# A change to a kernel

A Trainium2 kernel in raw Bass. Each change is traced through the code before it is run; then its result is given, and at the end why.

## The inputs

The reference program's inputs, by name, type and shape:

~~~text
x: float32 [16, 56, 256]
ctx_1024: float32 [16, 1500, 128]
mask_BxS2_bf1: bool [16, 1500]
L0_xattn_Wq: float32 [256, 2048]
L0_xattn_Wk: float32 [128, 1024]
L0_xattn_Wv: float32 [128, 1024]
L0_xattn_Wo: float32 [2048, 256]
L0_ffn_factors: float32 [8, 256, 256]
L0_ffn_bias: float32 [256]
L1_xattn_Wq: float32 [256, 2048]
L1_xattn_Wk: float32 [128, 2048]
L1_xattn_Wv: float32 [128, 2048]
L1_xattn_Wo: float32 [2048, 256]
L1_xattn_gq: float32 [128]
L1_xattn_gk: float32 [128]
L1_ffn_w_router: float32 [256, 16]
L1_ffn_we1: float32 [16, 256, 128]
L1_ffn_we3: float32 [16, 256, 128]
L1_ffn_we2: float32 [16, 128, 256]
L1_ffn_ws1: float32 [256, 512]
L1_ffn_ws3: float32 [256, 512]
L1_ffn_ws2: float32 [512, 256]
~~~

## The kernel

This version passes the check below. Parts that the changes do not touch are left out, as marked.

~~~python
# ... lines 1 to 3 stand in the diff
from concourse import mybir
F32 = mybir.dt.float32
F32R = mybir.dt.float32r
BF16 = mybir.dt.bfloat16
U8 = mybir.dt.uint8
ALU = mybir.AluOpType
ACT = mybir.ActivationFunctionType
AX = mybir.AxisListType
B, QS, D = 16, 56, 256
S, C = 1500, 128
H, HD, G0 = 16, 128, 8
KT, NT = 125, 12
QW, HALF = H * QS, H * QS // 2
TT, NTT = 112, 8
KC = D // 128
RANK, E, HS = 8, 16, 512
# ... lines 20 to 22 left out
RMS_EPS = 1e-5
MASKED = 32768.0
SCALE = float(HD) ** -0.5
# ... lines 26 to 53 stand in the diff
    dve.wait_ge(s.ln_stats, NTT)
    for j in range(NTT):
        dve.bn_aggr(m.meanvar[:, j, :], m.stats[:, j, :]).then_inc(s.ln_aggr, 1)
    dve.wait_ge(s.ln_aggr, NTT)
    dve.tensor_scalar(m.vareps[:, :], m.meanvar[:, :, 1], LN_EPS, None, ALU.add).then_inc(s.ln_var, 1)
# ... lines 59 to 61 left out
    for j in range(NTT):
        dve.tensor_scalar(m.xn[:, j, :], m.x[:, j, :], m.meanvar[:, j, 0:1], m.rstd[:, j:j + 1],
                          ALU.subtract, ALU.mult).then_inc(s.xn, 1)
# ... lines 65 to 72 left out
class Banks:
    def __init__(self, jobs, sems, count=8):
        self.jobs, self.sems, self.count = jobs, sems, count
    def number(self, n):
        return sum(j[0] == self.jobs[n][0] for j in self.jobs[:n + 1])
# ... lines 78 to 80 left out
def before_attention(nc, m, a, tag, sem):
    s = semaphores(sem, tag, LN_SEMAPHORES + ["ld_x", "ld_mask", "ld_const", "ld_w0", "ld_w1", "const", "ready", "on_act", "on_dve", "xnT",
                 "fold", "w_hi", "g_hi", "mcount"])
    jobs = [("act", "fold", i) for i in range(8)]
# ... lines 85 to 89 left out
    with ExitStack() as ctx:
        sb = lambda n, sh, dt: ctx.enter_context(nc.sbuf_tensor(f"{tag}_{n}", sh, dt))
# ... lines 92 to 102 left out
        def _(sp):
            sp.dma_start(wqT[:, :, :], a.wqT0).then_inc(s.ld_w0, 16)
            sp.dma_start(wkT0[:, :, :], a.wkT0).then_inc(s.ld_w0, 16)
            sp.dma_start(m.x[:, :, :], a.x).then_inc(s.ld_x, 16)
            sp.dma_start(wkT1[:, :, :], a.wkT1).then_inc(s.ld_w1, 16)
            sp.dma_start(wk1[:, :], a.wk1).then_inc(s.ld_w1, 16)
# ... lines 109 to 115 stand in the diff
            act.wait_ge(s.ld_w1, 32)
            act.activation(m.norm_hi[:, DVE_G * 512:], wk1[:, :], ACT.Copy).then_inc(s.w_hi, 1)
            for n, (who, kind, i) in enumerate(jobs):
                bank = bk[n % 8]
                if kind == "fold":
                    act.wait_ge(s.ready, n + 1)
                    act.activation(fold[:, 2 * i:2 * i + 2, :, :], bank[:, :], ACT.Copy, scale=SCALE).then_inc(s.on_act, 1)
                elif kind == "gram":
                    act.wait_ge(s.ready, n + 1)
                    act.activation(m.norm_hi[:, 512 * i:512 * i + 512], bank[:, :], ACT.Copy).then_inc(s.g_hi, 1)
                elif kind == "turn":
                    act.wait_ge(s.ready, n + 1)
                    act.activation(m.xnT[:, i // 2, HALF * (i % 2):HALF * (i % 2) + HALF], bank[:, 0:HALF],
                                   ACT.Copy).then_inc(s.on_act, 1)
# ... lines 130 to 135 left out
        def _(dve):
# ... lines 137 to 150 left out
            for n, (who, kind, i) in enumerate(jobs):
# ... lines 152 to 155 left out
                if kind == "gram":
                    dve.wait_ge(s.g_hi, i + 1)
                    cols = slice(512 * i, 512 * i + 512)
# ... lines 159 to 167 left out
        def _(pe):
            for n, (who, kind, i) in enumerate(jobs):
# ... lines 170 to 185 left out
                elif kind == "valid":
                    pe.wait_ge(s.mcount, 2)
                    pe.wait_ge(s.const, 1)
# ... lines 189 to 195 stand in the diff
                        last = pe.transpose(bank[:, TT * c:TT * c + TT], m.xn[:, j, 128 * (i // 2):128 * (i // 2) + 128],
                                            m.ident[0:TT, 0:TT])
                else:
                    if i == 0:
                        pe.wait_ge(s.on_act, 12)
                    h, half = i // 2, i % 2
                    for kc in range(KC):
                        last = pe.matmul(bank[:, 0:HALF], fold[:, h, kc, :], m.xnT[:, kc, HALF * half:HALF * half + HALF],
# ... lines 204 to 225 stand in the diff
        psum = lambda n, sh: ctx.enter_context(nc.psum_tensor(f"{tag}_{n}", sh, F32))
        land = sb("land", [C, S], F32)
# ... lines 228 to 235 stand in the diff
        acc = sb("acc", [KT, QW], F32)
# ... lines 237 to 243 stand in the diff
        psO = psum("psO", [128, 2, 512])
        block = ctx.enter_context(nc.Block())
        def bank_of(kind, t, half):
            return slots[:, ORDER.index((kind, t, half)) % 3, :]
        def wait_bank(pe, b, kind, t, half):
            at = ORDER.index((kind, t, half)) - 3
# ... lines 250 to 312 stand in the diff
                else:
# ... lines 314 to 360 stand in the diff
                    pool.tensor_tensor(acc[:, :], P[0][:, :], P[1][:, :], ALU.add).then_inc(s.acc, 1)
# ... lines 362 to 478 stand in the diff
                pe.wait_ge(s.acc, (NT - 1) * (b + 1))
                wait_bank(pe, b + 1, "D", 0, 0)
                out = bank_of("D", 0, 0)
                for j in range(QBLK):
# ... lines 483 to 485 left out
            def spread(b):
                pe.wait_ge(s.inv, b + 1)
                for half in range(2):
# ... lines 489 to 514 stand in the diff
                else:
# ... lines 516 to 552 stand in the diff
    s = semaphores(sem, tag, [
        "ld_land", "ld_nat0", "ld_nat1", "ctx_hi", "ctx_lo", "q_hi", "q_lo", "scores", "scaled", "probs", "pv", "acc",
        "den", "inv", "spread", "o_raw", "o_done"])
    LAG, NP = 2, 3
    with ExitStack() as ctx:
        sb = lambda n, sh, dt: ctx.enter_context(nc.sbuf_tensor(f"{tag}_{n}", sh, dt))
        psum = lambda n, sh: ctx.enter_context(nc.psum_tensor(f"{tag}_{n}", sh, F32))
        land = sb("land", [C, S], F32)
        chi = [sb(f"chi{i}", [C, S], F32R) for i in range(2)]
        clo = [sb(f"clo{i}", [C, S], F32R) for i in range(2)]
        nat = [sb(f"nat{i}", [KT, NT, C], F32) for i in range(2)]
        qhi = [sb(f"qhi{i}", [C, QW], F32R) for i in range(2)]
        qlo = [sb(f"qlo{i}", [C, QW], F32R) for i in range(2)]
        scaled = [sb(f"scaled{i}", [KT, QW], F32) for i in range(2)]
        P = [sb(f"probs{i}", [KT, QW], F32) for i in range(NP)]
        acc = sb("acc", [KT, QW], F32)
        norm_banks = psum("norm", [128, 2, 512])
        slots = psum("slots", [128, 2, 2, 512])
        psO = psum("psO", [128, 2, 512])
        block = ctx.enter_context(nc.Block())
        @block.sync
        def _(sp):
            def load_land(b):
                need(sp, s.ctx_lo, b)
                sp.dma_start(land[:, :], a.ctxT[:, bass.ds(b, 1), :]).then_inc(s.ld_land, 16)
            def load_nat(b, par):
                need(sp, s.pv, NT * (b - 1))
                sp.dma_start(nat[par][:, :, :], a.ctxN[bass.ds(b, 1), :, :, :]).then_inc((s.ld_nat0, s.ld_nat1)[par], 16)
            def body(b, par, nxt, nxt2):
                if nxt:
                    load_nat(b + 1, 1 - par)
                if nxt2:
                    load_land(b + 2)
# ... lines 586 to 590 left out
        def _(act):
            def high_parts(b, par):
                act.wait_ge(s.ld_land, 16 * (b + 1))
                need(act, s.scores, NT * (b - 1))
                act.activation(chi[par][:, :], land[:, :], ACT.Copy).then_inc(s.ctx_hi, 1)
                act.activation(qhi[par][:, :], m.qs[:, bass.ds(b, 1), :, :].rearrange("p o h q -> p (o h q)"),
                               ACT.Copy).then_inc(s.q_hi, 1)
            def exp(b, par, t):
                need(act, s.pv, NT * b + t + 1 - NP)
                if t >= NP:
                    need(act, s.acc, (NT - 1) * b + max(1, t - NP))
                else:
                    need(act, s.acc, (NT - 1) * b + t + 1 - NP)
                act.wait_ge(s.scaled, NT * b + t + 1)
                act.activation(P[t % NP][:, :], scaled[t % 2][:, :], ACT.Exp).then_inc(s.probs, 1)
            def values_out(b):
                act.wait_ge(s.pv, NT * b + NT)
                dst = m.qs[:, bass.ds(b, 1), :, :].rearrange("p o (a h) q -> p (o a) (h q)", a=2)
                act.activation(dst, psO[:, :, 0:HALF], ACT.Copy).then_inc(s.o_raw, 1)
            def body(b, par, nxt, nxt2):
# ... lines 611 to 618 stand in the diff
            high_parts(1, 1)
            for t in range(LAG):
                exp(0, 0, t)
            batches(act, body)
        @block.gpsimd
        def _(pool):
            def low_parts(b, par):
                pool.wait_ge(s.ctx_hi, b + 1)
                pool.tensor_tensor(clo[par][:, :], land[:, :], chi[par][:, :].bitcast(F32), ALU.subtract).then_inc(s.ctx_lo, 1)
            def add(b, par, t):
                pool.wait_ge(s.probs, NT * b + t + 1)
                if t == 1:
                    need(pool, s.den, b)
                    pool.tensor_tensor(acc[:, :], P[0][:, :], P[1][:, :], ALU.add).then_inc(s.acc, 1)
                else:
                    pool.wait_ge(s.acc, (NT - 1) * b + t - 1)
                    pool.tensor_tensor(acc[:, :], acc[:, :], P[t % NP][:, :], ALU.add).then_inc(s.acc, 1)
            def body(b, par, nxt, nxt2):
                for t in range(NT):
                    if t > 0:
                        add(b, par, t)
                    if t == 0 and nxt:
                        low_parts(b + 1, 1 - par)
# ... lines 642 to 644 left out
        def _(dve):
            def scale_scores(b, par, t):
                dve.wait_ge(s.scores, NT * b + t + 1)
                need(dve, s.probs, NT * b + t - 1)
                src = slots[0:KT, t % 2, :, 0:HALF].rearrange("p a (h q) -> p a h q", q=QS)
                rk = m.rk[:, bass.ds(b, 1), t, :].rearrange("p o (a h) -> p (o a) h", a=2).unsqueeze(3)
                dve.tensor_tensor(scaled[t % 2][:, :].rearrange("p (a h q) -> p a h q", a=2, q=QS), src,
                                  rk.to_broadcast([KT, 2, H // 2, QS]), ALU.mult).then_inc(s.scaled, 1)
            def query_low(b, par):
                dve.wait_ge(s.q_hi, b + 1)
                dve.tensor_tensor(qlo[par][:, :], m.qs[:, bass.ds(b, 1), :, :].rearrange("p o h q -> p (o h q)"),
                                  qhi[par][:, :].bitcast(F32), ALU.subtract).then_inc(s.q_lo, 1)
            def invert(b):
                dve.wait_ge(s.den, b + 1)
                dve.reciprocal(m.inv[0:QBLK, :], norm_banks[0:QBLK, 0, 0:TT]).then_inc(s.inv, 1)
            def normalise(b):
                dve.wait_ge(s.o_raw, b + 1)
                o = m.qs[:, bass.ds(b, 1), :, :].rearrange("p o (a h) q -> p (o a) (h q)", a=2)
                dve.wait_ge(s.spread, 2 * b + 2)
                dve.tensor_tensor(o, norm_banks[:, :, 0:HALF], o, ALU.mult).then_inc(s.o_done, 1)
# ... lines 665 to 672 stand in the diff
                        normalise(b - 1)
                    if nxt and t == 6:
                        query_low(b + 1, 1 - par)
# ... lines 676 to 682 left out
        def _(pe):
            def scores_half(b, par, t, half):
                if half == 0:
                    if t == 0:
                        pe.wait_ge(s.ctx_lo, b + 1)
                        pe.wait_ge(s.q_lo, b + 1)
                    need(pe, s.scaled, NT * b + t - 1)
                keys = slice(KT * t, KT * t + KT)
                cols = slice(HALF * half, HALF * half + HALF)
# ... lines 692 to 697 left out
            def values_half(b, par, t, half):
                if half == 0:
                    pe.wait_ge(s.probs, NT * b + t + 1)
                    if t == 0:
                        pe.wait_ge((s.ld_nat0, s.ld_nat1)[par], 8 * (b - par) + 16)
                        need(pe, s.o_raw, b)
                cols = slice(HALF * half, HALF * half + HALF)
                last = pe.matmul(psO[:, half, 0:HALF], nat[par][:, t, :], P[t % NP][:, cols], start=t == 0, stop=t == NT - 1)
                if half == 1:
                    last.then_inc(s.pv, 1)
            def sums(b):
                pe.wait_ge(s.acc, (NT - 1) * (b + 1))
                need(pe, s.o_done, b)
                for j in range(QBLK):
                    last = pe.matmul(norm_banks[:, 0, 0:TT], m.row_of[0:KT, 127 - j:255 - j], acc[:, TT * j:TT * j + TT],
                                     start=j == 0, stop=j == QBLK - 1)
                last.then_inc(s.den, 1)
            def spread(b):
# ... lines 716 to 722 stand in the diff
                start = isinstance(b, int) and b == 0
                for t in range(NT):
# ... lines 725 to 732 stand in the diff
                        values_half(b, par, t, half)
            for t in range(LAG):
# ... lines 735 to 739 left out
def between_layers(nc, m, a, tag, sem):
# ... lines 741 to 744 left out
    jobs = [("act", "vo", i) for i in range(8)]
# ... lines 746 to 751 left out
    with ExitStack() as ctx:
        sb = lambda n, sh, dt: ctx.enter_context(nc.sbuf_tensor(f"{tag}_{n}", sh, dt))
# ... lines 754 to 760 left out
        bias = sb("bias", [TT, D], F32)
# ... lines 762 to 782 left out
        def _(act):
# ... lines 784 to 801 left out
            for n in range(NQ + 3):
# ... lines 803 to 806 left out
                if 1 <= n <= NQ:
                    act.wait_ge(s.ms, n)
                    need(act, s.rinv, n - 2)
                    act.activation(std[(n - 1) % 2][:, :], bk[4 + (n - 1) % 2][:, 0:HALF], ACT.Sqrt, bias=m.eps[:, 0:1],
                                   scale=1.0 / HD).then_inc(s.std, 1)
# ... lines 812 to 919 left out
    jobs = [("act", "vo", i) for i in range(8)]
# ... lines 921 to 926 left out
        sb = lambda n, sh, dt: ctx.enter_context(nc.sbuf_tensor(f"{tag}_{n}", sh, dt))
# ... lines 928 to 967 left out
            def body(e, par, more):
                need(sp, s.w_lo, e - 1)
                sp.dma_start(we[par][:, :], a.experts[bass.ds(e, 1), :, :]).then_inc((s.ld_e0, s.ld_e1)[par], 16)
# ... lines 971 to 1000 left out
            def body(e, par, more):
                if more:
                    weights_high(e + 1, 1 - par)
                for half in range(2):
                    act.wait_ge(s.h1, 2 * e + half + 1)
                    need(act, s.hid, 2 * e + half - 1)
                    act.activation(silu[half][:, :], bk[half][:, 0:HALF], ACT.Silu).then_inc(s.silu, 1)
                    cols = slice(HALF * half, HALF * half + HALF)
                    need(act, s.y, 4 * (e - 1))
                    act.wait_ge(s.hid, 2 * e + half + 1)
                    act.activation(hhi[par][:, cols], hid[par][:, cols], ACT.Copy).then_inc(s.h_hi, 1)
# ... lines 1012 to 1016 left out
            def body(e, par, more):
                need(pool, s.y, 4 * (e - 1))
                pool.wait_ge(s.w_hi, e + 1)
                pool.tensor_tensor(wlo[par][:, :], we[par][:, :], whi[par][:, :].bitcast(F32), ALU.subtract).then_inc(s.w_lo, 1)
# ... lines 1021 to 1153 left out
def build(nc, a, out):
    with ExitStack() as ctx:
        sb = lambda n, sh, dt: ctx.enter_context(nc.sbuf_tensor(n, sh, dt))
        sem = lambda n: ctx.enter_context(nc.semaphore(n))
        m = Buffers()
        m.qs = sb("qs", [128, B, H, QS], F32)
        m.rk = sb("rk", [KT, B, NT, H], F32)
# ... lines 1161 to 1167 stand in the diff
            with ExitStack() as inner:
                add = lambda n, sh: inner.enter_context(nc.sbuf_tensor(f"{args[0]}_{n}", sh, F32))
                if run is before_attention:
# ... lines 1171 to 1188 left out
def kernel(**inputs):
# ... lines 1190 to 1202 left out
    side = lambda w: w.reshape(-1, 2, 128, 128).transpose(0, 2, 1, 3).reshape(-1, 128, 256)
    arrays = {
        "x": c(i["x"].reshape(8, 112, 256).transpose(1, 0, 2)),
        "ctxT": c(ctx.transpose(2, 0, 1)),
        "ctxN": c(ctx.reshape(16, 12, 125, 128).transpose(0, 2, 1, 3)),
# ... lines 1208 to 1214 stand in the diff
        "factors": c(i["L0_ffn_factors"].reshape(8, 2, 128, 256).transpose(2, 1, 0, 3)),
        "bias": i["L0_ffn_bias"].reshape(1, 256),
        "wq1": chunks(i["L1_xattn_Wq"]), "wkT1": heads(i["L1_xattn_Wk"], 16), "wvT1": heads(i["L1_xattn_Wv"], 16),
# ... lines 1218 to 1231 left out
~~~

## The check

Each version is built for the chip and then run in the instruction-level simulator with its race detector on. The run must end, and the outputs must be finite and agree with the reference within bounds. A version can fail by a data race, a semaphore race, a deadlock, NaN or inf, wrong values, a read of memory that it has not written, or a refusal by the build. The simulator fills memory that was never written with NaN and refuses most reads of bytes that still belong to an earlier tile.

## Change 1, to the kernel above

~~~diff
--- before.py
+++ after.py
@@ -1,3 +1,5 @@
+import collections
+import itertools
 from collections import namedtuple
 from contextlib import ExitStack
 import concourse.bass as bass
@@ -26,28 +28,37 @@
 QBLK = 8
 NG = 4
 DVE_G = 3
-STEPS = ["MMMMMM", "MMMMMMM", "MMMMMMA", "MMMMMA", "NATNTN"] + ["NNNANN"] * 5 + ["NANNAN"] * 2
-SIDE = "".join(STEPS)
-NSIDE = len(SIDE)
-STEP_AT = [sum(len(x) for x in STEPS[:t]) for t in range(NT + 1)]
-PLACES = {kind: [k for k in range(NSIDE) if SIDE[k] == kind] for kind in "MTNA"}
-SIDE_V = sum(x != "A" for x in SIDE)
-SIDE_A = SIDE.count("A")
+NPROD, LAG_N, NLOW = 4, 2, 4
+NBLK = NT * DVE_G
+Job = namedtuple("Job", "kind b i")
+STEPS = ["MNMANM", "MNMANMN"] + ["NMNAMNM"] * 4 + ["NNMANMN"] * 3 + ["NTANTNN", "NANNA", ""]
+JOBS, STEP_JOBS = [], {}
+def plan():
+    made = collections.Counter()
+    def add(kind, b):
+        JOBS.append(Job(kind, b, made[kind, b]))
+        made[kind, b] += 1
+        return len(JOBS) - 1
+    STEP_JOBS[-1, 0] = [add(kind, 0) for kind in "M" * (2 * NT) + "TT"]
+    for b in range(B):
+        for t in range(NT):
+            STEP_JOBS[b, t] = [add(kind, b + 1 if kind in "MT" else b) for kind in STEPS[t] if kind in "NA" or b + 1 < B]
+    assert all(made[kind, b] == n for b in range(B) for kind, n in zip("MTNA", (2 * NT, 2, NBLK, NT)))
+plan()
+COUNTS = {kinds: list(itertools.accumulate(job.kind in kinds for job in JOBS)) for kinds in ("A", "N", "MTN")}
+def number(n, kinds):
+    return COUNTS[kinds][n]
+def job_at(kind, b, i):
+    return JOBS.index(Job(kind, b, i))
+def last_of(b, kinds):
+    return max(n for t in range(NT) for n in STEP_JOBS.get((b, t), []) if JOBS[n].kind in kinds) if b >= 0 else 2 * NT - 1
 ORDER = [("S", 0, 0), ("S", 0, 1), ("S", 1, 0), ("S", 1, 1), ("D", 0, 0), ("E", 0, 0), ("E", 0, 1)]
 ORDER += [("S", t, half) for t in range(2, NT) for half in range(2)]
 assert len(ORDER) % 3 == 0
-NBLK = NT * DVE_G
-assert (SIDE.count("M"), SIDE.count("T"), SIDE.count("N"), SIDE_A) == (2 * NT, 2, NBLK, NT)
 def need(eng, sem, value):
     if isinstance(value, int) and value <= 0:
         return
     eng.wait_ge(sem, value)
-def side_number(k):
-    return SIDE[:k].count(SIDE[k])
-def side_done(s, batch, k):
-    if SIDE[k] == "A":
-        return s.side_act, SIDE_A * batch + SIDE[:k + 1].count("A")
-    return s.side_dve, SIDE_V * batch + sum(x != "A" for x in SIDE[:k + 1])
 def layer_norm_vector(dve, m, s):
     for j in range(NTT):
         dve.bn_stats(m.stats[:, j, :], m.x[:, j, :]).then_inc(s.ln_stats, 1)
@@ -109,7 +120,6 @@
             sp.dma_start(masku[:, :, :], a.mask_cols).then_inc(s.ld_mask, 16)
             sp.dma_start(m.ident[:, :], a.ident).then_inc(s.ld_const, 16)
             sp.dma_start(m.row_of[:, :], a.row_of).then_inc(s.ld_const, 16)
-            sp.dma_start(m.pick[:, :, :], a.pick).then_inc(s.ld_const, 16)
         @block.scalar
         def _(act):
             layer_norm_scalar(act, m, s)
@@ -189,7 +199,7 @@
                     last = pe.matmul(bank[:, 0:B], m.ones[0:KT, :], msum[:, :], start=True, stop=True)
                 elif kind == "turn":
                     if i == 0:
-                        pe.wait_ge(s.ld_const, 48)
+                        pe.wait_ge(s.ld_const, 32)
                         pe.wait_ge(s.xn, NTT)
                     for c in range(4):
                         j = 4 * (i % 2) + c
@@ -204,22 +214,17 @@
                                          start=kc == 0, stop=kc == KC - 1)
                 last.then_inc(s.ready, 1)
 def batches(eng, body):
-    body(0, 0, True, True)
-    body(1, 1, True, True)
-    with eng.Fori(1, B // 2 - 1) as i:
-        body(2 * i, 0, True, True)
-        body(2 * i + 1, 1, True, True)
-    body(B - 2, 0, True, False)
-    body(B - 1, 1, False, False)
-def tile_ahead(lag, b, par, t, nxt):
+    for b in range(B):
+        body(b, b % 2, b + 1 < B, b + 2 < B)
+def tile_ahead(lag, b, t):
     if t + lag < NT:
-        return [(b, par, t + lag)]
-    return [(b + 1, 1 - par, t + lag - NT)] if nxt else []
+        return [(b, t + lag)]
+    return [(b + 1, t + lag - NT)] if b + 1 < B else []
 def first_attention(nc, m, a, tag, sem):
     s = semaphores(sem, tag, [
         "ld_land", "ld_nat0", "ld_nat1", "ctx_hi", "ctx_lo", "q_hi", "q_lo", "nat_hi", "xq", "shift",
         "scores", "probs", "pv", "acc", "den", "inv", "spread", "o_raw", "o_done",
-        "side_pe", "side_dve", "side_act", "ksum", "rk_pre", "act_passed", "dve_passed"])
+        "side_pe", "side_dve", "side_act", "half_sum", "ksum", "rk_pre"])
     NP = 3
     with ExitStack() as ctx:
         sb = lambda n, sh, dt: ctx.enter_context(nc.sbuf_tensor(f"{tag}_{n}", sh, dt))
@@ -228,8 +233,7 @@
         chi = [sb(f"chi{i}", [C, S], F32R) for i in range(2)]
         clo = [sb(f"clo{i}", [C, S], F32R) for i in range(2)]
         nat = [sb(f"nat{i}", [KT, NT, C], F32) for i in range(2)]
-        nhi = sb("nhi", [KT, NT, C], F32R)
-        xq = sb("xq", [KT, NT, C], F32)
+        xq = sb("xq", [KT, NT, C], F32R)
         qhi = [sb(f"qhi{i}", [C, QW], F32R) for i in range(2)]
         qlo = [sb(f"qlo{i}", [C, QW], F32R) for i in range(2)]
         P = [sb(f"probs{i}", [KT, QW], F32) for i in range(NP)]
@@ -237,7 +241,7 @@
         top = sb("top", [KT, QW], F32)
         negmax = sb("negmax", [TT, QBLK], F32)
         shift = [sb(f"shift{i}", [TT, QW], F32R) for i in range(2)]
-        prod = [sb(f"prod{i}", [KT, 4, C], F32) for i in range(2)]
+        prod = [sb(f"prod{i}", [KT, 4, C], F32) for i in range(NPROD)]
         msq = sb("msq", [KT, NT, H], F32)
         side = [psum(f"side{i}", [128, 512]) for i in range(3)]
         slots = psum("slots", [128, 3, 512])
@@ -250,63 +254,66 @@
             while True:
                 if at < 0:
                     b, at = b - 1, at + len(ORDER)
-                if isinstance(b, int) and b < 0:
+                if b < 0:
                     return
                 kind, t, half = ORDER[at]
-                if kind == "S" and isinstance(b, int) and b == B:
-                    at -= 3
-                    continue
-                if kind == "S":
-                    return need(pe, s.probs, 2 * (NT * b + t) + half + 1)
-                if not (isinstance(b, int) and b == 0):
-                    return pe.wait_ge(*((s.inv, b) if kind == "D" else (s.o_done, 2 * b - 1 + half)))
+                if kind == "S" and b < B:
+                    return pe.wait_ge(s.probs, 2 * (NT * b + t) + half + 1)
+                if kind == "D" and b > 0:
+                    return pe.wait_ge(s.inv, b)
+                if kind == "E" and b > 0:
+                    return pe.wait_ge(s.o_done, 2 * b - 1 + half)
                 at -= 3
+        def side_done(eng, n):
+            if JOBS[n].kind == "A":
+                eng.wait_ge(s.side_act, number(n, "A"))
+            else:
+                eng.wait_ge(s.side_dve, number(n, "MTN"))
         @block.sync
         def _(sp):
             def load_land(b):
-                need(sp, s.ctx_lo, b)
-                sp.dma_start(land[:, :], a.ctxT[:, bass.ds(b, 1), :]).then_inc(s.ld_land, 16)
-            def load_nat(b, par):
+                need(sp, s.ctx_lo, NLOW * b)
+                sp.dma_start(land[:, :], a.ctxT[:, b, :]).then_inc(s.ld_land, 16)
+            def load_nat(b):
                 need(sp, s.pv, NT * (b - 1))
-                sp.dma_start(nat[par][:, :, :], a.ctxN[bass.ds(b, 1), :, :, :]).then_inc((s.ld_nat0, s.ld_nat1)[par], 16)
-            def body(b, par, nxt, nxt2):
-                if nxt:
-                    load_nat(b + 1, 1 - par)
-                if nxt2:
-                    load_land(b + 2)
+                need(sp, s.xq, b - 1)
+                sp.dma_start(nat[b % 2][:, :, :], a.ctxN[b, :, :, :]).then_inc((s.ld_nat0, s.ld_nat1)[b % 2], 16)
             load_land(0)
-            load_nat(0, 0)
+            load_nat(0)
             load_land(1)
-            batches(sp, body)
+            for b in range(1, B):
+                load_nat(b)
+                if b + 1 < B:
+                    load_land(b + 1)
         @block.scalar
         def _(act):
-            def high_parts(b, par):
+            def high_parts(b):
                 act.wait_ge(s.ld_land, 16 * (b + 1))
-                need(act, s.scores, 2 * NT * (b - 1))
-                act.activation(chi[par][:, :], land[:, :], ACT.Copy).then_inc(s.ctx_hi, 1)
-                act.activation(qhi[par][:, :], m.qs[:, bass.ds(b, 1), :, :].rearrange("p o h q -> p (o h q)"),
-                               ACT.Copy).then_inc(s.q_hi, 1)
-            def nat_high(b, par):
-                act.wait_ge((s.ld_nat0, s.ld_nat1)[par], 8 * (b - par) + 16)
-                need(act, s.xq, b)
-                act.activation(nhi[:, :, :], nat[par][:, :, :], ACT.Copy).then_inc(s.nat_hi, 1)
-            def norms(b, par, k):
-                t = side_number(k)
-                act.wait_ge(s.side_pe, NSIDE * b + k + 1)
+                if b >= 2:
+                    act.wait_ge(s.scores, 2 * NT * (b - 1))
+                    act.wait_ge(s.side_pe, last_of(b - 2, "NA") + 1)
+                act.activation(chi[b % 2][:, :], land[:, :], ACT.Copy).then_inc(s.ctx_hi, 1)
+                act.activation(qhi[b % 2][:, :], m.qs[:, b, :, :].rearrange("p h q -> p (h q)"), ACT.Copy).then_inc(s.q_hi, 1)
+            def nat_high(b):
+                act.wait_ge((s.ld_nat0, s.ld_nat1)[b % 2], 16 * (b // 2) + 16)
+                if b > 0:
+                    act.wait_ge(s.side_dve, number(last_of(b - 1, "N"), "MTN"))
+                act.activation(xq[:, :, :], nat[b % 2][:, :, :], ACT.Copy).then_inc(s.nat_hi, 1)
+            def norms(n):
+                b, t = JOBS[n].b, JOBS[n].i
+                act.wait_ge(s.side_pe, n + 1)
                 if t == 0:
                     need(act, s.rk_pre, b)
-                bank = side[k % 3]
+                bank = side[n % 3]
                 for c in range(4):
                     sq = bank[0:KT, 128 * c:128 * c + 128]
                     last = act.activation(sq, sq, ACT.Square, accum_out=msq[:, t, 12 + c:13 + c])
                 last.then_inc(s.side_act, 1)
             def norms_out(b):
                 act.wait_ge(s.ksum, NBLK * (b + 1))
-                act.wait_ge(s.side_act, SIDE_A * (b + 1))
-                act.sem_inc(s.act_passed, 1)
-                act.activation(m.rk[:, bass.ds(b, 1), :, :].rearrange("p o t h -> p (o t) h"), msq[:, :, :], ACT.Copy,
-                               bias=RMS_EPS, scale=1.0 / HD).then_inc(s.rk_pre, 1)
-            def exp(b, par, t):
+                act.wait_ge(s.side_act, NT * (b + 1))
+                act.activation(m.rk[:, b, :, :], msq[:, :, :], ACT.Copy, bias=RMS_EPS, scale=1.0 / HD).then_inc(s.rk_pre, 1)
+            def exp(b, t):
                 need(act, s.pv, NT * b + t + 1 - NP)
                 if t >= NP:
                     need(act, s.acc, (NT - 1) * b + max(1, t - NP))
@@ -314,47 +321,43 @@
                     need(act, s.acc, (NT - 1) * b + t + 1 - NP)
                 for i in range(2):
                     act.wait_ge(s.scores, 2 * (NT * b + t) + i + 1)
-                    act.sem_inc(s.act_passed, 1)
-                    bias = m.mask_bias[:, bass.ds(b, 1), t].rearrange("p o -> p o")
                     act.activation(P[t % NP][:, HALF * i:HALF * i + HALF], bank_of("S", t, i)[0:KT, 0:HALF], ACT.Exp,
-                                   bias=bias).then_inc(s.probs, 1)
+                                   bias=m.mask_bias[:, b, t:t + 1]).then_inc(s.probs, 1)
             def values_out(b):
                 act.wait_ge(s.pv, NT * b + NT)
-                dst = m.qs[:, bass.ds(b, 1), :, :].rearrange("p o (a h) q -> p (o a) (h q)", a=2)
-                act.activation(dst, psO[:, :, 0:HALF], ACT.Copy, scale=m.valid[:, bass.ds(b, 1)]).then_inc(s.o_raw, 1)
-            def body(b, par, nxt, nxt2):
+                dst = m.qs[:, b, :, :].rearrange("p (a h) q -> p a (h q)", a=2)
+                act.activation(dst, psO[:, :, 0:HALF], ACT.Copy, scale=m.valid[:, b:b + 1]).then_inc(s.o_raw, 1)
+            high_parts(0)
+            nat_high(0)
+            high_parts(1)
+            exp(0, 0)
+            for b in range(B):
                 for t in range(NT):
-                    if t == NT - 1 and nxt2:
-                        high_parts(b + 2, par)
-                    for tile in tile_ahead(1, b, par, t, nxt):
+                    if t == NT - 1 and b + 2 < B:
+                        high_parts(b + 2)
+                    for tile in tile_ahead(1, b, t):
                         exp(*tile)
-                    if t == 0:
-                        norms_out(b)
-                    if nxt and t == 1:
-                        nat_high(b + 1, 1 - par)
-                    if nxt:
-                        for k in range(STEP_AT[t], STEP_AT[t + 1]):
-                            if SIDE[k] == "A":
-                                norms(b + 1, 1 - par, k)
+                    for n in STEP_JOBS[b, t]:
+                        if JOBS[n].kind == "A":
+                            norms(n)
                 values_out(b)
-            high_parts(0, 0)
-            nat_high(0, 0)
-            act.wait_ge(s.ctx_lo, 1)
-            high_parts(1, 1)
-            for k in range(NSIDE):
-                if SIDE[k] == "A":
-                    norms(0, 0, k)
-            exp(0, 0, 0)
-            batches(act, body)
+                norms_out(b)
+                if b + 1 < B:
+                    nat_high(b + 1)
         @block.gpsimd
         def _(pool):
-            def low_parts(b, par):
+            def context_low(b, i):
                 pool.wait_ge(s.ctx_hi, b + 1)
-                pool.tensor_tensor(clo[par][:, :], land[:, :], chi[par][:, :].bitcast(F32), ALU.subtract).then_inc(s.ctx_lo, 1)
+                cols = slice(S // NLOW * i, S // NLOW * (i + 1))
+                pool.tensor_tensor(clo[b % 2][:, cols], land[:, cols], chi[b % 2][:, cols].bitcast(F32),
+                                   ALU.subtract).then_inc(s.ctx_lo, 1)
+            def query_low(b):
                 pool.wait_ge(s.q_hi, b + 1)
-                pool.tensor_tensor(qlo[par][:, :], m.qs[:, bass.ds(b, 1), :, :].rearrange("p o h q -> p (o h q)"),
-                                   qhi[par][:, :].bitcast(F32), ALU.subtract).then_inc(s.q_lo, 1)
-            def add(b, par, t):
+                if b >= 2:
+                    pool.wait_ge(s.scores, 2 * NT * (b - 1))
+                pool.tensor_tensor(qlo[b % 2][:, :], m.qs[:, b, :, :].rearrange("p h q -> p (h q)"),
+                                   qhi[b % 2][:, :].bitcast(F32), ALU.subtract).then_inc(s.q_lo, 1)
+            def add(b, t):
                 pool.wait_ge(s.probs, 2 * (NT * b + t + 1))
                 if t == 1:
                     need(pool, s.den, b)
@@ -362,117 +365,134 @@
                 else:
                     pool.wait_ge(s.acc, (NT - 1) * b + t - 1)
                     pool.tensor_tensor(acc[:, :], acc[:, :], P[t % NP][:, :], ALU.add).then_inc(s.acc, 1)
-            def body(b, par, nxt, nxt2):
+            def halve(n):
+                buf = prod[(number(n, "N") - 1) % NPROD]
+                pool.wait_ge(s.side_dve, number(n, "MTN"))
+                pool.tensor_tensor(buf[:, :, 0:C // 2], buf[:, :, 0:C // 2], buf[:, :, C // 2:C], ALU.add).then_inc(s.half_sum, 1)
+            for i in range(NLOW):
+                context_low(0, i)
+            query_low(0)
+            for b in range(B):
                 for t in range(NT):
                     if t > 0:
-                        add(b, par, t)
-                    if t == 0 and nxt:
-                        low_parts(b + 1, 1 - par)
-            low_parts(0, 0)
-            batches(pool, body)
+                        add(b, t)
+                    if b + 1 < B:
+                        if t < NLOW:
+                            context_low(b + 1, t)
+                        elif t == NLOW:
+                            query_low(b + 1)
+                    for n in STEP_JOBS[b, t]:
+                        if JOBS[n].kind == "N":
+                            halve(n)
         @block.vector
         def _(dve):
-            def keep_max(b, par, k):
-                i = side_number(k)
-                t, half = i // 2, i % 2
+            def keep_max(n):
+                b, t, half = JOBS[n].b, JOBS[n].i // 2, JOBS[n].i % 2
                 cols = slice(HALF * half, HALF * half + HALF)
-                bank = side[k % 3][0:KT, 0:HALF]
-                bias = m.mask_bias[:, bass.ds(b, 1), t].rearrange("p o -> p o")
-                if t > 0:
-                    dve.wait_ge(*side_done(s, b, PLACES["M"][i - 2]))
-                dve.wait_ge(s.side_pe, NSIDE * b + k + 1)
+                bank = side[n % 3][0:KT, 0:HALF]
+                bias = m.mask_bias[:, b, t:t + 1]
+                dve.wait_ge(s.side_pe, n + 1)
                 if t == 0:
                     dve.tensor_scalar(top[:, cols], bank, bias, None, ALU.add).then_inc(s.side_dve, 1)
                 else:
+                    dve.wait_ge(s.side_dve, number(job_at("M", b, JOBS[n].i - 2), "MTN"))
                     dve.scalar_tensor_tensor(top[:, cols], bank, bias, top[:, cols], ALU.add, ALU.max).then_inc(s.side_dve, 1)
-            def turn_max(b, par, k):
-                i = side_number(k)
-                dve.wait_ge(s.side_pe, NSIDE * b + k + 1)
+            def turn_max(n):
+                b, i = JOBS[n].b, JOBS[n].i
+                dve.wait_ge(s.side_pe, n + 1)
                 need(dve, s.shift, b)
-                bank = side[k % 3][0:TT, 0:4 * KT].rearrange("p (j k) -> p j k", k=KT)
+                bank = side[n % 3][0:TT, 0:4 * KT].rearrange("p (j k) -> p j k", k=KT)
                 dve.tensor_reduce(negmax[:, 4 * i:4 * i + 4], bank, AX.X, ALU.max, negate=True).then_inc(s.side_dve, 1)
                 if i == 1:
-                    dve.wait_ge(*side_done(s, b, k))
+                    dve.wait_ge(s.side_dve, number(n, "MTN"))
                     need(dve, s.scores, 2 * NT * (b - 1))
-                    dve.tensor_tensor(shift[par][:, :].rearrange("p (j c) -> p j c", c=TT),
+                    dve.tensor_tensor(shift[b % 2][:, :].rearrange("p (j c) -> p j c", c=TT),
                                       negmax[:, :].unsqueeze(2).to_broadcast([TT, QBLK, TT]),
                                       m.ident[0:TT, 0:TT].unsqueeze(1).to_broadcast([TT, QBLK, TT]),
                                       ALU.mult).then_inc(s.shift, 1)
-            def add_products(b, i):
-                t, g = i // DVE_G, i % DVE_G
-                dve.wait_ge(*side_done(s, b, PLACES["N"][i]))
-                dve.tensor_reduce(msq[:, t, 4 * g:4 * g + 4], prod[i % 2][:, :, :], AX.X, ALU.add).then_inc(s.ksum, 1)
-            def norms(b, par, k):
-                i = side_number(k)
+            def twice_less_high(b):
+                dve.wait_ge(s.nat_hi, b + 1)
+                dve.scalar_tensor_tensor(xq[:, :, :].bitcast(F32), nat[b % 2][:, :, :], 2.0, xq[:, :, :].bitcast(F32),
+                                         ALU.mult, ALU.subtract).then_inc(s.xq, 1)
+            def multiply(n):
+                b, i, g = JOBS[n].b, JOBS[n].i, number(n, "N") - 1
                 if i == 0:
-                    dve.wait_ge(s.nat_hi, b + 1)
-                    dve.scalar_tensor_tensor(xq[:, :, :], nat[par][:, :, :], 2.0, nhi[:, :, :].bitcast(F32),
-                                             ALU.mult, ALU.subtract).then_inc(s.xq, 1)
                     dve.wait_ge(s.xq, b + 1)
+                need(dve, s.ksum, g + 1 - NPROD)
+                dve.wait_ge(s.side_pe, n + 1)
+                bank = side[n % 3][0:KT, :].rearrange("p (h c) -> p h c", c=C)
+                xt = xq[:, i // DVE_G, :].bitcast(F32)
+                dve.tensor_tensor(prod[g % NPROD][:, :, :], bank, xt.unsqueeze(1).to_broadcast([KT, 4, C]),
+                                  ALU.mult).then_inc(s.side_dve, 1)
+            def add_up(b, i):
+                t, g, at = i // DVE_G, i % DVE_G, NBLK * b + i
+                if i == 0:
                     need(dve, s.rk_pre, b)
-                need(dve, s.ksum, NBLK * b + i - 1)
-                dve.wait_ge(s.side_pe, NSIDE * b + k + 1)
-                bank = side[k % 3][0:KT, :].rearrange("p (h c) -> p h c", c=C)
-                dve.tensor_tensor(prod[i % 2][:, :, :], bank, xq[:, i // DVE_G, :].unsqueeze(1).to_broadcast([KT, 4, C]),
-                                  ALU.mult).then_inc(s.side_dve, 1)
-                if i > 0:
-                    add_products(b, i - 1)
-                if i == NBLK - 1:
-                    add_products(b, i)
-            def side_job(b, par, k):
-                {"M": keep_max, "N": norms, "T": turn_max}[SIDE[k]](b, par, k)
+                dve.wait_ge(s.half_sum, at + 1)
+                dve.tensor_reduce(msq[:, t, 4 * g:4 * g + 4], prod[at % NPROD][:, :, 0:C // 2], AX.X, ALU.add).then_inc(s.ksum, 1)
+            def side_job(n):
+                if JOBS[n].kind == "M":
+                    keep_max(n)
+                elif JOBS[n].kind == "T":
+                    turn_max(n)
+                elif JOBS[n].kind == "N":
+                    multiply(n)
+                    if JOBS[n].i >= LAG_N:
+                        add_up(JOBS[n].b, JOBS[n].i - LAG_N)
             def invert(b):
                 dve.wait_ge(s.den, b + 1)
                 dve.reciprocal(m.inv[0:QBLK, :], bank_of("D", 0, 0)[0:QBLK, 0:TT]).then_inc(s.inv, 1)
             def normalise(b):
                 dve.wait_ge(s.o_raw, b + 1)
-                o = m.qs[:, bass.ds(b, 1), :, :].rearrange("p o (a h) q -> p (o a) (h q)", a=2)
+                o = m.qs[:, b, :, :].rearrange("p (a h) q -> p a (h q)", a=2)
                 for half in range(2):
                     dve.wait_ge(s.spread, 2 * b + half + 1)
                     dve.tensor_tensor(o[:, half, :], bank_of("E", 0, half)[:, 0:HALF], o[:, half, :],
                                       ALU.mult).then_inc(s.o_done, 1)
-            def body(b, par, nxt, nxt2):
-                start = isinstance(b, int) and b == 0
+            for n in STEP_JOBS[-1, 0]:
+                side_job(n)
+            twice_less_high(0)
+            for b in range(B):
                 for t in range(NT):
-                    if t == 0 and nxt:
-                        side_job(b + 1, 1 - par, 0)
-                    if t == 0 and not start:
+                    jobs = STEP_JOBS[b, t]
+                    if t == 0 and b > 0:
+                        if b + 1 < B:
+                            side_job(jobs[0])
+                            jobs = jobs[1:]
                         invert(b - 1)
-                    if t == 1 and not start:
+                        twice_less_high(b)
+                    if t == 1 and b > 0:
                         normalise(b - 1)
-                    if nxt:
-                        for k in range(max(1, STEP_AT[t]), STEP_AT[t + 1]):
-                            if SIDE[k] != "A":
-                                side_job(b + 1, 1 - par, k)
-            for k in range(NSIDE):
-                if SIDE[k] != "A":
-                    side_job(0, 0, k)
-            batches(dve, body)
+                    for n in jobs:
+                        side_job(n)
+                    if t == NT - 1:
+                        for i in range(NBLK - LAG_N, NBLK):
+                            add_up(b, i)
             invert(B - 1)
             normalise(B - 1)
         @block.tensor
         def _(pe):
-            def scores_half(b, par, t, half):
+            def scores_half(b, t, half):
                 if half == 0 and t == 0:
-                    pe.wait_ge(s.ctx_lo, b + 1)
+                    pe.wait_ge(s.ctx_lo, NLOW * (b + 1))
                     pe.wait_ge(s.q_lo, b + 1)
                     pe.wait_ge(s.shift, b + 1)
                 wait_bank(pe, b, "S", t, half)
                 keys = slice(KT * t, KT * t + KT)
                 cols = slice(HALF * half, HALF * half + HALF)
                 out = bank_of("S", t, half)[0:KT, 0:HALF]
-                pe.matmul(out, clo[par][:, keys], qhi[par][:, cols], start=True, stop=False)
-                pe.matmul(out, chi[par][:, keys], qlo[par][:, cols], start=False, stop=False)
-                pe.matmul(out, chi[par][:, keys], qhi[par][:, cols], start=False, stop=False)
-                pe.matmul(out, m.ones_r[:, :], shift[par][:, cols], start=False, stop=True).then_inc(s.scores, 1)
-            def values_half(b, par, t, half):
+                pe.matmul(out, clo[b % 2][:, keys], qhi[b % 2][:, cols], start=True, stop=False)
+                pe.matmul(out, chi[b % 2][:, keys], qlo[b % 2][:, cols], start=False, stop=False)
+                pe.matmul(out, chi[b % 2][:, keys], qhi[b % 2][:, cols], start=False, stop=False)
+                pe.matmul(out, m.ones_r[:, :], shift[b % 2][:, cols], start=False, stop=True).then_inc(s.scores, 1)
+            def values_half(b, t, half):
                 if half == 0:
                     pe.wait_ge(s.probs, 2 * (NT * b + t + 1))
                     if t == 0:
-                        pe.wait_ge((s.ld_nat0, s.ld_nat1)[par], 8 * (b - par) + 16)
+                        pe.wait_ge((s.ld_nat0, s.ld_nat1)[b % 2], 16 * (b // 2) + 16)
                         need(pe, s.o_raw, b)
                 cols = slice(HALF * half, HALF * half + HALF)
-                last = pe.matmul(psO[:, half, 0:HALF], nat[par][:, t, :], P[t % NP][:, cols], start=t == 0, stop=t == NT - 1)
+                last = pe.matmul(psO[:, half, 0:HALF], nat[b % 2][:, t, :], P[t % NP][:, cols], start=t == 0, stop=t == NT - 1)
                 if half == 1:
                     last.then_inc(s.pv, 1)
             def sums(b):
@@ -489,26 +509,24 @@
                     wait_bank(pe, b + 1, "E", 0, half)
                     out = bank_of("E", 0, half)
                     for j in range(4):
-                        last = pe.matmul(out[:, TT * j:TT * j + TT], m.pick[:, 4 * half + j, :], m.inv[:, :],
+                        last = pe.matmul(out[:, TT * j:TT * j + TT], m.ident[:, 4 * half + j:4 * half + j + 1].to_broadcast([128, 128]), m.inv[:, :],
                                          start=True, stop=True)
                     last.then_inc(s.spread, 1)
-            def side_job(b, par, k):
-                kind, i = SIDE[k], side_number(k)
-                bank = side[k % 3]
-                if k == 0:
-                    pe.wait_ge(s.ctx_hi, b + 1)
-                    pe.wait_ge(s.q_hi, b + 1)
-                if k >= 3:
-                    pe.wait_ge(*side_done(s, b, k - 3))
-                elif not (isinstance(b, int) and b == 0):
-                    pe.wait_ge(*side_done(s, b - 1, max(j for j in range(NSIDE) if j % 3 == k)))
+            def side_job(n):
+                kind, b, i = JOBS[n]
+                bank = side[n % 3]
+                if n >= 3:
+                    side_done(pe, n - 3)
                 if kind == "M":
                     t, half = i // 2, i % 2
-                    last = pe.matmul(bank[0:KT, 0:HALF], chi[par][:, KT * t:KT * t + KT],
-                                     qhi[par][:, HALF * half:HALF * half + HALF], start=True, stop=True)
+                    if i == 0:
+                        pe.wait_ge(s.ctx_hi, b + 1)
+                        pe.wait_ge(s.q_hi, b + 1)
+                    last = pe.matmul(bank[0:KT, 0:HALF], chi[b % 2][:, KT * t:KT * t + KT],
+                                     qhi[b % 2][:, HALF * half:HALF * half + HALF], start=True, stop=True)
                 elif kind == "T":
                     if i == 0:
-                        pe.wait_ge(*side_done(s, b, PLACES["M"][-1]))
+                        side_done(pe, last_of(b - 1, "M"))
                     for c in range(4):
                         j = 4 * i + c
                         last = pe.transpose(bank[0:TT, KT * c:KT * c + KT], top[:, TT * j:TT * j + TT], m.ident[0:KT, 0:KT])
@@ -516,37 +534,33 @@
                     t, g = (i // DVE_G, i % DVE_G) if kind == "N" else (i, DVE_G)
                     keys, cols = slice(KT * t, KT * t + KT), slice(512 * g, 512 * g + 512)
                     if kind == "A":
-                        if t == 0:
-                            pe.wait_ge(s.ctx_lo, b + 1)
-                        pe.matmul(bank[0:KT, :], clo[par][:, keys], m.norm_hi[:, cols], start=True, stop=False)
-                    pe.matmul(bank[0:KT, :], chi[par][:, keys], m.norm_lo[:, cols], start=kind == "N", stop=False)
-                    last = pe.matmul(bank[0:KT, :], chi[par][:, keys], m.norm_hi[:, cols], start=False, stop=True)
+                        pe.matmul(bank[0:KT, :], clo[b % 2][:, keys], m.norm_hi[:, cols], start=True, stop=False)
+                    pe.matmul(bank[0:KT, :], chi[b % 2][:, keys], m.norm_lo[:, cols], start=kind == "N", stop=False)
+                    last = pe.matmul(bank[0:KT, :], chi[b % 2][:, keys], m.norm_hi[:, cols], start=False, stop=True)
                 last.then_inc(s.side_pe, 1)
-            def body(b, par, nxt, nxt2):
-                start = isinstance(b, int) and b == 0
+            for n in STEP_JOBS[-1, 0]:
+                side_job(n)
+            for half in range(2):
+                scores_half(0, 0, half)
+            for b in range(B):
                 for t in range(NT):
-                    jobs = list(range(STEP_AT[t], STEP_AT[t + 1])) if nxt else []
+                    jobs = list(STEP_JOBS[b, t])
                     def side_jobs(count):
-                        for k in jobs[:count]:
-                            side_job(b + 1, 1 - par, k)
+                        for n in jobs[:count]:
+                            side_job(n)
                         del jobs[:count]
-                    if t == 1 and not start:
+                    if t == 1 and b > 0:
                         spread(b - 1)
                     for half in range(2):
-                        for tile in tile_ahead(1, b, par, t, nxt):
+                        for tile in tile_ahead(1, b, t):
                             scores_half(*tile, half)
-                        if half == 1 and t == 0 and not start:
+                        if half == 1 and t == 0 and b > 0:
                             sums(b - 1)
                         side_jobs(len(jobs) // (4 - half))
-                    values_half(b, par, t, 0)
+                    values_half(b, t, 0)
                     side_jobs(len(jobs) // 2)
-                    values_half(b, par, t, 1)
+                    values_half(b, t, 1)
                     side_jobs(len(jobs))
-            for k in range(NSIDE):
-                side_job(0, 0, k)
-            for half in range(2):
-                scores_half(0, 0, 0, half)
-            batches(pe, body)
             sums(B - 1)
             spread(B - 1)
 def second_attention(nc, m, a, tag, sem):
@@ -611,8 +625,8 @@
                 for t in range(NT):
                     if t == NT - LAG and nxt2:
                         high_parts(b + 2, par)
-                    for tile in tile_ahead(LAG, b, par, t, nxt):
-                        exp(*tile)
+                    for bt, tt in tile_ahead(LAG, b, t):
+                        exp(bt, bt % 2, tt)
                 values_out(b)
             high_parts(0, 0)
             act.wait_ge(s.ctx_lo, 1)
@@ -665,8 +679,8 @@
             def body(b, par, nxt, nxt2):
                 start = isinstance(b, int) and b == 0
                 for t in range(NT):
-                    for tile in tile_ahead(LAG, b, par, t, nxt):
-                        scale_scores(*tile)
+                    for bt, tt in tile_ahead(LAG, b, t):
+                        scale_scores(bt, bt % 2, tt)
                     if t == 0 and not start:
                         invert(b - 1)
                     if t == 1 and not start:
@@ -716,7 +730,7 @@
                 pe.wait_ge(s.inv, b + 1)
                 for half in range(2):
                     for j in range(4):
-                        last = pe.matmul(norm_banks[:, half, TT * j:TT * j + TT], m.pick[:, 4 * half + j, :], m.inv[:, :],
+                        last = pe.matmul(norm_banks[:, half, TT * j:TT * j + TT], m.ident[:, 4 * half + j:4 * half + j + 1].to_broadcast([128, 128]), m.inv[:, :],
                                          start=True, stop=True)
                     last.then_inc(s.spread, 1)
             def body(b, par, nxt, nxt2):
@@ -725,8 +739,8 @@
                     if t == 1 and not start:
                         spread(b - 1)
                     for half in range(2):
-                        for tile in tile_ahead(LAG, b, par, t, nxt):
-                            scores_half(*tile, half)
+                        for bt, tt in tile_ahead(LAG, b, t):
+                            scores_half(bt, bt % 2, tt, half)
                         if half == 1 and t == 0 and not start:
                             sums(b - 1)
                     for half in range(2):
@@ -1161,7 +1175,6 @@
         m.ident = sb("ident", [128, 128], F32)
         m.ones = sb("ones", [128, 128], F32)
         m.row_of = sb("row_of", [128, 255], F32)
-        m.pick = sb("pick", [128, QBLK, 128], F32)
         m.inv = sb("inv", [128, TT], F32)
         m.eps = sb("eps", [128, 1], F32)
         def with_norm_buffers(run, *args):
@@ -1208,7 +1221,6 @@
         "mask_cols": c(mask.reshape(16, 12, 125).transpose(2, 0, 1)),
         "ident": np.eye(128, dtype=np.float32),
         "row_of": np.repeat(np.eye(1, 255, 127, dtype=np.float32), 128, axis=0),
-        "pick": np.repeat(np.eye(128, 8, dtype=np.float32)[:, :, None], 128, axis=2),
         "tri": np.tril(np.ones((16, 16), np.float32), -1).reshape(1, 16, 16),
         "wqT0": heads(i["L0_xattn_Wq"], 16), "wkT0": heads(i["L0_xattn_Wk"], 8), "wvT0": heads(i["L0_xattn_Wv"], 8),
         "wo0": c(i["L0_xattn_Wo"].reshape(16, 128, 256).transpose(1, 0, 2)),
~~~

### Trace

1. Hunks in diff order.
 - Header: two imports; `STEPS`, `JOBS`, `STEP_JOBS`, `COUNTS`, `number`, `job_at`, `last_of` replace the `SIDE` tables.
 - `before_attention`: the `m.pick` load goes, and the `ld_const` wait is 32 instead of 48.
 - `batches` and `tile_ahead` are unrolled, with Python integers.
 - `first_attention` buffers: `nhi` goes, `xq` becomes F32R, `prod` has 4 buffers; semaphore `half_sum` is added, two "passed" marks go.
 - Sync: `load_nat` also waits on `xq`. Scalar: `high_parts` also waits on `side_pe`; `nat_high` writes `xq`.
 - GpSimd: `context_low` in four pieces, `query_low`, `halve`. Vector: `twice_less_high` in place, `multiply`, `add_up`.
 - Tensor: N and A jobs of batch b now run within batch b; `spread` uses a broadcast `m.ident` column.
 - `second_attention`: call shapes and the same `spread` operand. `build` and `kernel`: `pick` goes.

2. Plan counts. M per step: 3, 3, 4×3, 3×2 = 24. T is 2. N: 2+3+12+12+4 = 33 over the first ten steps, plus three in the eleventh; A is 10 plus two. These meet the assertion's 24, 2, 36, 12. The batch -1 entry makes jobs 0 to 25 for batch 0's M and T; for b = 15, `b + 1 < B` drops M and T.

3. `number` indexes a running sum of booleans, so `number(0, "MTN")` is `True`. As a Python integer that is 1, the intended count. Every later entry is an ordinary integer.

4. Does each engine take jobs in `JOBS` order? Tensor uses `del jobs[:count]`, in order. Vector at t=0 takes `jobs[0]`, then `invert`, `twice_less_high` and the rest, still in order. Thus `side_dve` counts M, T, N exactly, `side_act` counts A, and `side_pe` is n+1. Bank n % 3 is reused only after `side_done(pe, n - 3)`, so neither Scalar nor Vector is still on that PSUM bank.

5. Can `high_parts(b)` overwrite `chi[b%2]` under a live side job? N and A of b-2 now read it late. The line `act.wait_ge(s.side_pe, last_of(b - 2, "NA") + 1)` with `scores` at 24(b-1) covers all of them; M jobs are earlier on the same in-order engine. For b=2 the last N/A is in step (0, 10), as step 11 is empty. `clo` pieces follow `ctx_hi`, so inherit the order. `query_low` has its own `scores` wait. All Tensor readers are covered.

6. Land. `load_land(b)` waits `ctx_lo` ≥ 4b, which is four pieces for each of batches 0..b-1; pieces are 375 columns and disjoint. Tensor waits 4(b+1) before scores of batch b, and that also precedes the A jobs of b, whose removed explicit wait was the same condition. The first score of b is issued in step (b-1, 11), or the preamble for b=0.

7. The single `xq`. ACT writes the rounded copy, then Vector waits `nat_hi` b+1 and writes 2·nat − xq in place over identical elements. Is the next copy early? `nat_high(b)` waits `side_dve` ≥ `number(last_of(b - 1, "N"), "MTN")`, the last multiply of b-1, the last reader. The multiply for i=0 waits `xq` b+1, and later multiplies sit behind it on Vector. Reads and the second write use `.bitcast(F32)`, so the F32R tile does not round the difference.

8. `nat`. `load_nat(b)` overwrites batch b-2: `pv` ≥ 12(b-1) covers the matmuls, `xq` ≥ b-1 covers `twice_less_high(b-2)` and, through `nat_hi`, ACT's read. The same waits put earlier `ld_nat` waits behind the new increment: b=2 issues after xq 1 and pv 12, when both waits for 16 have passed. No ambiguous count arises.

9. `prod` with four slots. `multiply` of global g waits `ksum` ≥ g-3, so sums 0..g-4 are finished. `halve` waits that multiply's `side_dve`, writes columns 0..63 onto themselves plus 64..127, and increments `half_sum`; `add_up` waits `half_sum` at+1. Trip g=4 waits ksum 1: after multiply i=3, sums 0 and 1 have been issued. The last two sums are issued at t=11, so 36 per batch reach `norms_out`. `msq` reuse is held by `rk_pre` for i=0. SBUF operands suit GpSimd; no PSUM is touched.

10. `top` and `negmax`. M with t=0 of batch b+1 waits `side_pe` n+1, which is after T of b in Tensor order, so `top` is free. T waits the last M through `last_of(b - 1, "M")`; for b=0 this is job 23. `negmax` waits `shift` b.

11. Deadlock at the start? ACT's `high_parts(1)` needs `ld_land` 32, hence `ctx_lo` 4, hence only `high_parts(0)`. Vector's `twice_less_high(0)` needs `nat_high(0)`, earlier on ACT. Scores (0,0) need `shift` 1 from Vector's 26 jobs, none of which needs ACT after `high_parts(0)`.

12. Deadlock at a middle boundary. ACT ends batch b with `values_out` (pv 12(b+1)), `norms_out` (ksum 36(b+1)), `nat_high(b+1)`. Tensor's step 11 needs `probs` (b, 11), from ACT step 10, and Vector's tail sums need GpSimd step 10, which needs ACT step 9. Next, Tensor issues one M job, then `sums(b)`, then the N job; Vector takes M, `invert(b)`, `twice_less_high(b+1)`, N. The order agrees. At step 1 `spread` waits `inv` and E's bank waits `probs` from ACT step 0. GpSimd's add at t=1 waits `den`, already issued. No cycle closes.

13. Bank walk. For b = B, D is at index 1: S with b == B is skipped by 3 to index 25 of batch 15, same slot, so the tail is guarded. For b=0, D and E fall through to S slots.

14. `pick[:, k, :]` was the k-th unit column repeated 128 times; `m.ident[:, k:k+1].to_broadcast([128, 128])` names the same values with a zero free step, with partitions still from dim 0, as the Trainium skill asks in its SBUF page. `ident` is loaded in `before_attention`. The skill does not forbid a zero step in the stationary operand. Two DMAs of 16 now make `ld_const` 32. Whether an omitted line still reads `m.pick` is not shown.

15. `second_attention` receives integers in `bass.ds(b, 1)`, already used for the edge batches; `par` is `bt % 2` and flags match the former edges. SBUF per partition falls: 6144 + 4096 bytes leave, 4096 arrive.

16. Forecast: no fault found. The riskiest access is the in-place rewriting of `xq` across batches, closed by `act.wait_ge(s.side_dve, number(last_of(b - 1, "N"), "MTN"))`. Residual risk lies in the broadcast stationary operand and omitted lines.

Verdict before the run: it passes the check (chance of passing: 82 in 100).

### Result

The version passed the check. It also gave the right result on a Trainium2 chip.

## Why change 1 passed

A near version deadlocked:

~~~text
DeadlockException: Deadlock detected!
simulate(): machine quiescent with 17 timeline(s) still parked — deadlock:
  Core 0: DVE waits for an instruction of its own.
  The program has branches, so an instruction said to be still to come may never run.
  Core 0: DVE is stuck at I-8780 (EventSemaphore, just before kernel.py:425): l0_xq (Sem128) is 15 and must be >= 16. DVE I-8785 (TensorScalarPtr, kernel.py:415) would add 1, but comes 3 instructions after this wait, on the same engine.
  Core 0: ACT is stuck at I-2691 (Activation, kernel.py:324): l0_scores (Sem130) is 364 and must be >= 365. PE I-15059 (Matmult, kernel.py:487) would add 1, but comes 12 i
~~~

From that version to this one:

~~~diff
--- before.py
+++ after.py
@@ -457,9 +457,9 @@
                     jobs = STEP_JOBS[b, t]
                     if t == 0 and b > 0:
-                        for n in jobs[:1]:
-                            side_job(n)
+                        if b + 1 < B:
+                            side_job(jobs[0])
+                            jobs = jobs[1:]
                         invert(b - 1)
                         twice_less_high(b)
-                        jobs = jobs[1:]
                     if t == 1 and b > 0:
                         normalise(b - 1)
~~~

The easiest place to break is Vector's step 0 of the last batch. `STEP_JOBS[15, 0]` comes from "MNMANM", and since `b + 1 < B` is false for b = 15, the M jobs drop out and N, A, N remain. The first job is then the N job with i = 0, and `multiply` starts with `dve.wait_ge(s.xq, b + 1)`, a wait for 16.

The sixteenth increment comes only from `twice_less_high(15)`, on the same engine. In this version `if b + 1 < B:` guards the early `side_job(jobs[0])`, so at b = 15 `invert(14)` and `twice_less_high(15)` come before any N job. For b = 1 to 14 the early job is an M, which needs no `xq`.

The near version ran `for n in jobs[:1]: side_job(n)` at step 0 of every batch after the first, batch 15 included. Its message matches: DVE waits with `l0_xq` at 15 for 16, and the instruction that would add 1 comes 3 instructions later on DVE. ACT's wait for `l0_scores` 365 (batch 15, tile 2) is a consequence: likely Tensor stands in `spread(14)`, waiting for the `invert(14)` held behind DVE.

The deciding rule comes from the code and the message: an engine cannot pass a wait whose only remaining increment follows it on its own queue.

The trace in hindsight. The forecast was right. Step 12 decided the middle boundary correctly, but no step walked step 0 of batch 15, the place where the near version hangs.

Step 4 is false there: "Vector at t=0 takes `jobs[0]`, then `invert`, `twice_less_high` and the rest". That holds for b = 1 to 14 only; at b = 15 the first job, an N, comes after `twice_less_high(15)`. The job order it concludes still holds.

Step 13 says "D is at index 1": D is at index 4 of `ORDER`, and the walk's `at` starts at 1. Its landing on index 25 of batch 15 is right.

The result settles step 14's doubt about the broadcast `m.ident` operand, on the chip too, and step 16's about left-out lines.

To carry over. When a schedule table drops job kinds in the last batch, walk that batch's first step by hand: check which job is now first and whether its wait is met only by a later instruction on the same engine.
